# A change to a kernel

A Trainium2 kernel in Tile for eight cores. Each change is traced through the code before it is run; then its result is given, and at the end why.

## The inputs

From the reference program:

~~~python
kernel_name = 'mk_conv_seq_d1_conv_nchw256_150d15'
_drawn_inputs = setup_float32
def setup_float32(seed: int = 0):
    np.random.seed(seed)
    _w = jnp.asarray
    def _rec_inputs():
        import jax
        import jax.numpy as jnp
        _gk = jax.random.key(0)
        x = -7.109e-05 + 0.9999 * jax.random.normal(jax.random.fold_in(_gk, 1), (4, 256, 256, 256), jnp.float32)
        return x
    x = _rec_inputs()
    def _L0_conv_setup():
        import jax, jax.numpy as jnp
        from jax import lax
        import numpy as np
        K = 3
        def _hamming2d():
            return jnp.asarray(np.outer(np.hamming(K), np.hamming(K)), dtype=jnp.float32)
        key = jax.random.key(0)
        k1, k2, k3 = jax.random.split(key, 3)
        B, C, H, W = (4, 256, 256, 256)
        comp = 64
        x = jax.random.normal(k1, (B, C, H, W), dtype=jnp.float32)
        w_comp = jax.random.normal(k2, (comp, C), dtype=jnp.float32) * np.sqrt(2.0 / (C + comp))
        w_gen = jax.random.normal(k3, (K * K, comp, 3, 3), dtype=jnp.float32) * 0.001
        b_gen = jnp.zeros((K * K,), dtype=jnp.float32)
        return {'x': x, 'w_comp': w_comp, 'w_gen': w_gen, 'b_gen': b_gen}
    _L0_conv_all = _L0_conv_setup()
    _L0_conv_in = {k: v for k, v in _L0_conv_all.items() if k in ('w_comp', 'w_gen', 'b_gen', )}
    del _L0_conv_all
    return {
        "x": x,
        "L0_conv_w_comp": _L0_conv_in["w_comp"],
        "L0_conv_w_gen": _L0_conv_in["w_gen"],
        "L0_conv_b_gen": _L0_conv_in["b_gen"],
    }
def setup_float32(seed=0):
    import zlib
    import numpy as np
    out = dict(_drawn_inputs(seed))
    spreads = {'L0_conv_b_gen': (0.0, 0.8)}
    factors = {'L0_conv_w_comp': 8.0, 'L0_conv_w_gen': 8.0}
    for name, (base, spread) in spreads.items():
        noise = np.random.default_rng([zlib.crc32(name.encode()), seed]).standard_normal(out[name].shape)
        drawn = base * np.exp(spread * noise) if base else spread * noise
        out[name] = jnp.asarray(drawn.astype(out[name].dtype))
    for name, factor in factors.items():
        out[name] = (out[name] * factor).astype(out[name].dtype)
    return out
def setup_inputs():
    return {k: jnp.asarray(v).astype(jnp.bfloat16) for k, v in setup_float32(0).items()}
~~~

## The kernel

This version passes the check below.

~~~python
import numpy as np
import ml_dtypes
import concourse.bass as bass
from concourse import mybir
from concourse.libnrt import (
    PhysicalAddress,
    get_dma_mask_from_physical,
    logical_to_physical_core_id,
)
BF = mybir.dt.bfloat16
F32 = mybir.dt.float32
ALU = mybir.AluOpType
ACTF = mybir.ActivationFunctionType
POOL = mybir.EngineType.Pool
H = W = 256
NB = 4
NW = 7
NS = 2
TR, TC = 4, 16
HR, HC = TR + 2, TC + 2
NPX = HR * HC
NT = W // TC
HI = [57 * i % 256 for i in range(9)]
KI = [(9 * h) // 256 for h in HI]
STRIPS = 9 * NB
LROWS = 44
PLANE = LROWS * W
ZW = W + 2
ZU = 69
def input_shard_spec():
    return {}
def _tables():
    zt = np.zeros((128, 8, ZU + 128), np.float32)
    for c in range(8):
        for k in range(9):
            zt[c * 9 + k, c, ZU + (k // 3) * HC + k % 3] = -1.0
    pick = np.zeros((128, 3, 9), np.float32)
    for ky in range(3):
        for kx in range(3):
            for k in range(9):
                p = (ky * 3 + kx) * 9 + k
                pick[p, kx, k] = 1.0
    win = np.hamming(3)
    ham = np.tile(np.outer(win, win).astype(np.float32).reshape(1, 9), (128, 1))
    wrap = np.ones((8, 128, 2), np.float32)
    wrap[1, :, 0] = 0.0
    wrap[7, :, 1] = 0.0
    return zt, pick, ham, wrap
def _low8(mask):
    out = n = 0
    for i in range(16):
        if mask >> i & 1 and n < 8:
            out |= 1 << i
            n += 1
    return out
def _root(arm):
    phys = logical_to_physical_core_id(
        arm.logical - arm.logical % 8, arm.node_id_4, trn_type="TRN2"
    )
    return (
        PhysicalAddress.from_phys(phys, node_id=arm.node_id_4),
        get_dma_mask_from_physical(int(arm) % 128, phys),
    )
def _merge(*jobs):
    live = [[g, 0, n] for g, n in jobs]
    while live:
        job = min(live, key=lambda j: (j[1] + 0.5) / j[2])
        try:
            next(job[0])
            job[1] += 1
        except StopIteration:
            live.remove(job)
        yield
def _chain(*gens):
    for g in gens:
        yield from g
def _run(g):
    for _ in g:
        pass
def kernel(tc, ins, outs):
    nc = tc.nc
    x, out = ins["x"], outs[0]
    wcomp, wgen, bgen = ins["L0_conv_w_comp"], ins["L0_conv_w_gen"], ins["L0_conv_b_gen"]
    zt_np, pick_np, ham_np, wrap_np = _tables()
    eye_np = np.eye(128, dtype=np.float32)
    cat = np.concatenate(
        [eye_np, pick_np.reshape(128, 27), zt_np.reshape(128, -1)], axis=1
    )
    t_cat = nc.inline_tensor(cat.astype(ml_dtypes.bfloat16), name="tcat")
    t_ham = nc.inline_tensor(ham_np, name="tham")
    t_wrap = nc.inline_tensor(wrap_np, name="twrap")
    pid = nc.partition_id()
    xr = x.rearrange("b (h p) r w -> b p h (r w)", h=2)
    orr = out.rearrange("b (h p) r w -> b p h (r w)", h=2)
    planes = [tc.dram_tile([10 * PLANE], BF, name=f"planes{b}") for b in range(NB)]
    with (
        tc.sbuf_pool(name="const", bufs=1) as cp,
        tc.sbuf_pool(name="xin", bufs=3) as xp,
        tc.sbuf_pool(name="work", bufs=2) as wp,
        tc.sbuf_pool(name="xts", bufs=4) as xtp,
        tc.sbuf_pool(name="stage", bufs=3) as sp,
        tc.sbuf_pool(name="tmp", bufs=2) as tp,
        tc.psum_pool(name="pa", bufs=3) as pap,
        tc.psum_pool(name="po", bufs=2) as pop,
        tc.psum_pool(name="p1", bufs=1) as p1,
    ):
        wc = cp.tile([64, 256], BF, name="wc")
        nc.scalar.dma_start(out=wc[:], in_=wcomp[:, :])
        wg = cp.tile([64, 9, 9], BF, name="wg")
        nc.scalar.dma_start(out=wg[:], in_=wgen.rearrange("k o y x -> o k (y x)"))
        consts = cp.tile([128, cat.shape[1]], BF, name="consts")
        n0 = 128 + 27
        nc.scalar.dma_start(out=consts[:, 0:n0], in_=t_cat[:, 0:n0])
        wrapm = cp.tile([128, 2], F32, name="wrapm")
        nc.scalar.dma_start(
            out=wrapm[:],
            in_=t_wrap[bass.ds(pid, 1)].rearrange("o p s -> (o p) s"),
        )
        bias = cp.tile([128, 9], BF, name="bias")
        nc.scalar.dma_start(
            out=bias[:], in_=bgen.rearrange("(o k) -> o k", o=1).to_broadcast([128, 9])
        )
        hamt = cp.tile([128, 9], F32, name="hamt")
        nc.scalar.dma_start(out=hamt[:], in_=t_ham[:, :])
        nc.scalar.dma_start(out=consts[:, n0:], in_=t_cat[:, n0:])
        ident = consts[:, 0:128]
        pick = consts[:, 128:n0].rearrange("p (a k) -> p a k", a=3)
        seltab = consts[:, n0:].rearrange("p (c u) -> p c u", c=8)
        xsb = [cp.tile([128, 2 * HR * W + 2], BF, name=f"xs{i}") for i in range(3)]
        kab = [cp.tile([128, TC, 9], BF, name=f"ka{i}") for i in range(2)]
        xt = [cp.tile([128, 2, NT * NPX + 32], BF, name=f"xt{i}") for i in range(2)]
        zsh = [cp.tile([128, 8 * ZW + 2], BF, name=f"zsh{i}") for i in range(2)]
        zs = cp.tile([128, 48, ZW], BF, name="zs")
        wz = cp.tile([128, 2, 128], BF, name="wz")
        nc.vector.memset(wz[:, :, 81:128], 0.0)
        nc.vector.memset(zs[:, :, W:], 0.0)
        for t in zsh:
            nc.vector.memset(t[:, 0:2], 0.0)
        for t in xt:
            nc.vector.memset(t[:, :, NT * NPX :], 0.0)
        for t in xsb:
            nc.vector.memset(t[:, 0:1], 0.0)
            nc.vector.memset(t[:, 2 * HR * W + 1 :], 0.0)
        for h in range(2):
            pw = p1.tile([128, 81], F32, name="ps")
            nc.tensor.matmul(
                pw[:],
                wc[:, h * 128 : (h + 1) * 128],
                wg[:].rearrange("o k t -> o t k"),
                start=True,
                stop=True,
            )
            nc.vector.tensor_copy(wz[:, h, 0:81], pw[:])
        ring = cp.tile([128, NW, NS, 2048], BF, name="ring")
        count = {"c": 0, "s": 0, "z": 0}
        def evac(flag, dst, src):
            if flag:
                nc.scalar.copy(dst, src)
            else:
                nc.vector.tensor_copy(dst, src)
        def zrows(xtile, n, idx):
            for r0 in range(0, n, 2):
                m = min(2, n - r0)
                pz = pap.tile([128, 2, W], F32, name="pa")
                for h in range(2):
                    nc.tensor.matmul(
                        pz[:, 0:m, :],
                        wz[:, h, :],
                        xtile[:, h, r0 * W : (r0 + m) * W],
                        start=h == 0,
                        stop=h == 1,
                    )
                count["z"] += 1
                evac(True, zs[0:81, idx + r0 : idx + r0 + m, 0:W], pz[0:81, 0:m, :])
                yield
        def shift(eng, idx, n):
            t = zsh[count["c"] % 2]
            count["c"] += 1
            for ky in range(3):
                eng.dma_start(
                    out=t[27 * ky : 27 * ky + 27, 2 : 2 + n * ZW],
                    in_=zs[27 * ky : 27 * ky + 27, idx + ky : idx + ky + n, :].rearrange(
                        "p r w -> p (r w)"
                    ),
                )
            return t
        def softmax(eng, t, n, dst):
            ng = 2 * n
            shp = [128, ng, 9]
            pl = p1.tile(shp, F32, name="pl")
            nc.tensor.matmul(
                pl[:], ident, bias[:].unsqueeze(1).to_broadcast(shp), start=True, stop=False,
                skip_group_check=True,
            )
            for g in range(ng):
                f0 = 1 + (g // 2) * ZW + (g % 2) * 128
                for kx in range(3):
                    nc.tensor.matmul(
                        pl[:, g, :],
                        t[0:81, f0 + kx : f0 + kx + 128],
                        pick[0:81, kx, :],
                        start=False,
                        stop=(g == ng - 1 and kx == 2),
                        skip_group_check=True,
                    )
                if g % 4 == 3:
                    yield
            mx = tp.tile([128, ng], F32, name="mx")
            nc.vector.tensor_reduce(mx[:], pl[:], mybir.AxisListType.X, ALU.max)
            e = tp.tile(shp, F32, name="e")
            nc.vector.tensor_tensor(
                e[:], pl[:], mx[:].unsqueeze(2).to_broadcast(shp), ALU.subtract
            )
            yield
            nc.scalar.activation(e[:], e[:], ACTF.Exp)
            yield
            s1 = tp.tile([128, ng], F32, name="s1")
            nc.vector.tensor_reduce(s1[:], e[:], mybir.AxisListType.X, ALU.add)
            nc.vector.reciprocal(s1[:], s1[:])
            sm = tp.tile([128, n // 4, 9, 8], BF, name="sm")
            nc.vector.tensor_tensor(
                sm[:].rearrange("p a k g -> p a g k"),
                e[:].rearrange("p (a g) k -> p a g k", g=8),
                s1[:]
                .rearrange("p (a g) -> p a g", g=8)
                .unsqueeze(3)
                .to_broadcast([128, n // 4, 8, 9]),
                ALU.mult,
            )
            yield
            pt = p1.tile([72, n // 4, 128], F32, name="ps")
            for a in range(n // 4):
                nc.tensor.matmul(
                    pt[:, a, :],
                    sm[:, a].rearrange("p k g -> p (k g)"),
                    ident,
                    start=True,
                    stop=True,
                )
            st = tp.tile([72, n // 4, 128], BF, name="st")
            nc.scalar.copy(st[:], pt[:])
            for a in range(n // 4):
                eng.dma_start(out=dst(a), in_=st[:, a, :])
            yield
        def plane_ap(b, slot, row):
            d = planes[b]
            return bass.AP(
                tensor=d.tensor,
                offset=d.offset + slot * PLANE + row * W,
                ap=[[PLANE, 9], [128, 8], [1, 128]],
            )
        def tiles(xs, s, res):
            xtile = xt[s]
            base = xs[:, 0:1]
            pitch = NT * NPX + 32
            for h in range(2):
                nc.vector.tensor_copy(
                    xtile[:, h, 0 : NT * NPX].rearrange("p (t r c) -> p t r c", t=NT, r=HR),
                    bass.AP(
                        tensor=base.tensor,
                        offset=base.offset + h * HR * W,
                        ap=[list(base.ap[0]), [TC, NT], [W, HR], [1, HC]],
                    ),
                )
            nc.vector.tensor_copy(
                bass.AP(
                    tensor=xtile[:].tensor,
                    offset=xtile[:].offset,
                    ap=[
                        list(xtile[:].ap[0]),
                        [pitch, 2],
                        [HC, HR],
                        [(NT - 1) * NPX + HC - 1, 2],
                    ],
                ),
                bass.AP(
                    tensor=base.tensor,
                    offset=base.offset + 2,
                    ap=[list(base.ap[0]), [HR * W, 2], [W, HR], [W - 3, 2]],
                ),
            )
            xT = xtp.tile([128, NT, 256], BF, name="xT")
            res.append(xT)
            yield
            for g in range(NT // 2):
                pa = pap.tile([128, 2, 256], F32, name="pa")
                for i in range(2):
                    t = 2 * g + i
                    for h in range(2):
                        nc.tensor.matmul(
                            pa[:, i, h * 128 : (h + 1) * 128],
                            xtile[:, h, t * NPX : t * NPX + 128],
                            ident,
                            start=True,
                            stop=True,
                        )
                evac(g % 4 != 3, xT[0:NPX, 2 * g : 2 * g + 2, :], pa[0:NPX])
                yield
        def weights(ka, res):
            shp = [128, TC, 9]
            kr = tp.tile(shp, F32, name="kr")
            nc.vector.tensor_tensor(
                kr[:], ka[:], hamt[:].unsqueeze(1).to_broadcast(shp), ALU.mult
            )
            s2 = tp.tile([128, TC], F32, name="s2")
            nc.vector.tensor_reduce(s2[:], kr[:], mybir.AxisListType.X, ALU.add)
            nc.vector.tensor_scalar(s2[:], s2[:], 1e-8, None, ALU.add)
            yield
            nc.vector.reciprocal(s2[:], s2[:])
            kn = tp.tile(shp, BF, name="kn")
            nc.vector.tensor_tensor(
                kn[:], kr[:], s2[:].unsqueeze(2).to_broadcast(shp), ALU.mult
            )
            nc.vector.tensor_scalar(kn[:, :, 4], kn[:, :, 4], 2.0, None, ALU.subtract)
            yield
            pt = p1.tile([72, 2, 128], F32, name="ps")
            for a in range(2):
                nc.tensor.matmul(
                    pt[:, a, :],
                    kn[:, 8 * a : 8 * a + 8, :].rearrange("p c k -> p (c k)"),
                    ident,
                    start=True,
                    stop=True,
                )
            kt = tp.tile([72, 2, 128], BF, name="kt")
            nc.vector.tensor_copy(kt[:], pt[:])
            res.append(kt)
            yield
        def combine(xts, kts, emit):
            kt = kts[0]
            kb = wp.tile([128, 2, NT, 64], BF, name="kb")
            for r in range(TR):
                pk = p1.tile([128, TC, 2, NT], F32, name="pk")
                for c in range(TC):
                    off = ZU - (r * HC + c)
                    nc.tensor.matmul(
                        pk[:, c],
                        seltab[0:72, c % 8, off : off + 128],
                        kt[:, c // 8, :].rearrange("p (s r t) -> p s r t", s=2, r=TR)[
                            :, :, r, :
                        ],
                        start=True,
                        stop=True,
                    )
                evac(
                    r % 2,
                    kb[0:NPX, :, :, r * TC : (r + 1) * TC].rearrange("p s t c -> p c s t"),
                    pk[0:NPX],
                )
                yield
            for s in range(2):
                o = sp.tile([128, 2, TR, W], BF, name="o")
                for h in range(2):
                    for g in range(2):
                        po = pop.tile([128, 8, 64], F32, name="po")
                        for i in range(8):
                            t = 8 * g + i
                            nc.tensor.matmul(
                                po[:, i, :],
                                xts[s][0:NPX, t, h * 128 : (h + 1) * 128],
                                kb[0:NPX, s, t, :],
                                start=True,
                                stop=True,
                            )
                        dst = o[:, h, :, g * 128 : (g + 1) * 128].rearrange(
                            "p r (t c) -> p t r c", t=8
                        )
                        evac(h == 0 and g == 0, dst, po[:].rearrange("p t (r c) -> p t r c", r=TR))
                        yield
                emit(s, o)
        with tc.collective(
            replica_groups=[list(range(8))],
            shared_outs=[ring[:]],
            sems=(NW + 1) * NS,
        ) as c:
            recv = [[c.sems[w * NS + s] for s in range(NS)] for w in range(NW)]
            cred = c.sems[NW * NS :]
            c.wait_entry_barrier(synchronizes=[ring[:]])
            with tc.If(pid == 0) as cmp:
                for t in kab:
                    nc.gpsimd.memset(t[:], 0.0)
                nc.gpsimd.memset(zs[:, 5:7, :], 0.0)
                def part1(b):
                    eng = nc.sync
                    xa = xp.tile([128, 2, 8 * W], BF, name="x1")
                    eng.dma_start(out=xa[:, :, 0 : 5 * W], in_=xr[b, :, :, 251 * W : 256 * W])
                    xb = xp.tile([128, 2, 8 * W], BF, name="x1")
                    eng.dma_start(out=xb[:], in_=xr[b, :, :, 0 : 8 * W])
                    xc = xp.tile([128, 2, 8 * W], BF, name="x1")
                    eng.dma_start(out=xc[:, :, 0:W], in_=xr[b, :, :, 8 * W : 9 * W])
                    yield from zrows(xa, 5, 0)
                    yield from zrows(xb, 8, 7)
                    yield from zrows(xc, 1, 15)
                    eng = nc.scalar
                    t0 = shift(eng, 0, 4)
                    t1 = shift(eng, 6, 8)
                    yield from softmax(eng, t0, 4, lambda a: plane_ap(b, 1, 0))
                    yield from softmax(eng, t1, 8, lambda a: plane_ap(b, 0, 4 + 4 * a))
                def where(j, s, u):
                    n = 4 * j + 2 * s + u
                    return n // 4, n % 4, 28 + 57 * (n % 4)
                def prep(j, xts, kts):
                    eng = nc.gpsimd
                    ka = kab[j % 2]
                    for s in range(2):
                        xs = xsb[count["s"] % 3]
                        count["s"] += 1
                        for u in range(2):
                            b, i, h0 = where(j, s, u)
                            eng.dma_start(
                                out=xs[:, 1 : 1 + 2 * HR * W].rearrange(
                                    "p (h f) -> p h f", h=2
                                )[:, :, 3 * u * W : (3 * u + 3) * W],
                                in_=xr[b, :, :, (h0 - 1) * W : (h0 + 2) * W],
                            )
                            lo = (2 * i + 1) * PLANE + i * W
                            q = 64 * s + 3 * NT * u
                            eng.dma_start(
                                out=ka[q : q + NT].rearrange("p c k -> p (c k)"),
                                in_=planes[b][lo : lo + 9 * W].rearrange("(p f) -> p f", p=NT),
                            )
                        yield from tiles(xs, s, xts)
                    yield from weights(ka, kts)
                def own(j):
                    xts, kts = [], []
                    yield from prep(j, xts, kts)
                    def emit(s, o):
                        for u in range(2):
                            b, i, h0 = where(j, s, u)
                            nc.gpsimd.dma_start(
                                out=orr[b, :, :, h0 * W : (h0 + 1) * W], in_=o[:, :, 3 * u, :]
                            )
                    yield from combine(xts, kts, emit)
                def rounds():
                    for k in range(STRIPS):
                        for w in range(NW):
                            b, h0 = k // 9, 4 * w + HI[k % 9]
                            slot = ring[:, w, k % NS]
                            c.wait_inc(recv[w][k % NS], 8, acquire=[slot])
                            nc.sync.dma_start(
                                out=orr[b, :, :, h0 * W : (h0 + TR) * W],
                                in_=slot.rearrange("p (h f) -> p h f", h=2),
                            )
                        if k + NS < STRIPS:
                            c.remote_sem_update_broadcast(
                                cred[k % NS], release=[ring[:, :, k % NS]]
                            )
                            c.wait_inc(cred[k % NS], 2, block_collective=True)
                        yield
                with tc.manual_schedule(engines={mybir.EngineType.SP, POOL}):
                    _run(part1(0))
                    _run(_merge((own(0), 32), (part1(1), 24)))
                    _run(_merge((own(1), 32), (part1(2), 24)))
                    _run(_merge((own(2), 32), (part1(3), 24)))
                    _run(_merge((own(3), 32), (rounds(), 160)))
            with cmp.Else():
                eng = nc.sync
                m = eng.snap((pid + 6) % 7)
                r36 = eng.snap(m * 36)
                x1 = {}
                calc = {}
                def get(name):
                    if name not in calc:
                        if name == "last":
                            nx = eng.snap((m + 1) % 7)
                            v = eng.snap(nx * 36 + 4 * ((nx + 6) // 7))
                        elif name == "prev":
                            v = eng.snap((m * 36 + 255) % 256)
                        elif name == "wrapo":
                            v = nc.scalar.snap((1 - ((pid + 6) % 7) // 6) * PLANE)
                        elif name == "top":
                            v = eng.snap((m * 4 + 2 * ((6 - m) // 6) + 255) % 256)
                        else:
                            v = eng.snap((m * 4 + (HI[4] + 4) - 2 * (m // 6)) % 256)
                        calc[name] = v
                    return calc[name]
                def load1(b, u):
                    if u > 6 or (b, u) in x1:
                        return
                    xa = xp.tile([128, 2, 8 * W], BF, name="x1")
                    row, n = (
                        (get("prev"), 1)
                        if u == 0
                        else (get("last"), 5) if u == 6 else (r36 + 8 * (u - 1), 8)
                    )
                    eng.dma_start(
                        out=xa[:, :, 0 : n * W], in_=xr[b, :, :, bass.ds(row * W, n * W)]
                    )
                    x1[b, u] = (xa, n)
                def zunit(b, u):
                    xa, n = x1[b, u]
                    yield from zrows(xa, n, 0 if u == 0 else 43 if u == 6 else 8 * u - 7)
                    if u == 0:
                        nc.vector.tensor_scalar(
                            zs[0:81, 0, 0:W], zs[0:81, 0, 0:W], wrapm[0:81, 0:1], None, ALU.mult
                        )
                    if u == 6:
                        for d, f in ((41, 43), (42, 40)):
                            nc.vector.tensor_scalar(
                                zs[0:81, d, 0:W],
                                zs[0:81, f, 0:W],
                                wrapm[0:81, 1:2],
                                None,
                                ALU.mult,
                            )
                def write(b, ch):
                    if ch < 5:
                        return lambda a: plane_ap(b, 1, 8 * ch + 4 * a)
                    def dst(a):
                        d = planes[b][bass.ds(get("wrapo") + 40 * W, 8 * PLANE + 4 * W)]
                        return bass.AP(
                            tensor=d.tensor,
                            offset=d.offset,
                            ap=[[PLANE, 9], [128, 8], [1, 128]],
                        )
                    return dst
                shifted = {}
                def piece(b, v):
                    load1(b, v + 2)
                    jobs = []
                    if v <= 6:
                        jobs.append((zunit(b, v), 4))
                    if v >= 3:
                        ch = v - 3
                        n = 8 if ch < 5 else 4
                        jobs.append((softmax(nc.scalar, shifted.pop(ch), n, write(b, ch)), n // 2 + 4))
                    yield from _merge(*jobs)
                    if 2 <= v <= 7:
                        shifted[v - 2] = shift(nc.scalar, *((8 * (v - 2), 8) if v < 7 else (42, 4)))
                def pieces(lst):
                    for b, v in lst:
                        if v == 0:
                            load1(b, 0)
                            load1(b, 1)
                        yield from piece(b, v)
                def loadx(p):
                    xss = []
                    for s in range(2):
                        k = 2 * p + s
                        b, i = k // 9, k % 9
                        xs = xsb[count["s"] % 3]
                        count["s"] += 1
                        xv = xs[:, 1 : 1 + 2 * HR * W].rearrange("p (h f) -> p h f", h=2)
                        lo = 1 if i == 0 else 0
                        hi = 5 if i == 4 else 6
                        eng.dma_start(
                            out=xv[:, :, lo * W : hi * W],
                            in_=xr[
                                b,
                                :,
                                :,
                                bass.ds(m * (4 * W) + (HI[i] - 1 + lo) * W, (hi - lo) * W),
                            ],
                        )
                        if i == 0:
                            eng.dma_start(
                                out=xv[:, :, 0:W], in_=xr[b, :, :, bass.ds(get("top") * W, W)]
                            )
                        if i == 4:
                            eng.dma_start(
                                out=xv[:, :, 5 * W :],
                                in_=xr[b, :, :, bass.ds(get("bot") * W, W)],
                            )
                        xss.append(xs)
                    return xss
                def loadk(p):
                    ka = kab[p % 2]
                    for s in range(2):
                        k = 2 * p + s
                        b, i = k // 9, k % 9
                        o0 = (KI[i] + 1) * PLANE + i * W
                        eng.dma_start(
                            out=ka[64 * s : 64 * s + 64].rearrange("p c k -> p (c k)"),
                            in_=planes[b][o0 : o0 + 36 * W].rearrange("(p f) -> p f", p=64),
                        )
                    return ka
                def emitter(p):
                    def emit(s, o):
                        k = 2 * p + s
                        if k >= NS:
                            c.wait_inc(cred[k % NS], 2, block_collective=True)
                        for arm in tc.SwitchCoreId([POOL], n=128):
                            r = arm.logical % 8
                            if r:
                                pa, mask = _root(arm)
                                c.remote_dma(
                                    ring[:, r - 1, k % NS],
                                    o[:].rearrange("p h r w -> p (h r w)"),
                                    remote_sem=recv[r - 1][k % NS],
                                    pid=pa.pnc,
                                    routing_id=pa.rid,
                                    dma_engine_mask=_low8(mask),
                                )
                    return emit
                with tc.manual_schedule(engines={mybir.EngineType.SP}):
                    load1(0, 1)
                    load1(0, 0)
                    load1(0, 2)
                    xss = {}
                    def first(xts):
                        xss[0] = loadx(0)
                        for s in range(2):
                            yield from tiles(xss[0][s], s, xts)
                    st = {0: ([], [])}
                    _run(_merge((pieces([(0, v) for v in range(6)]), 44)))
                    _run(
                        _merge((pieces([(0, v) for v in range(6, 9)]), 22), (first(st[0][0]), 18))
                    )
                    _run(weights(loadk(0), st[0][1]))
                    xss[1] = loadx(1)
                    slots = {}
                    for b, (lo, hi) in ((1, (0, 3)), (2, (3, 8)), (3, (8, 12))):
                        for v in range(9):
                            slots.setdefault(lo + v * (hi - lo) // 9, []).append((b, v))
                    def prep(p, xs, xts, kts):
                        ka = loadk(p)
                        yield from _merge(
                            (_chain(tiles(xs[0], 0, xts), tiles(xs[1], 1, xts)), 18),
                            (weights(ka, kts), 6),
                        )
                    for p in range(18):
                        jobs = [(combine(st[p][0], st[p][1], emitter(p)), 12)]
                        if p < 17:
                            st[p + 1] = ([], [])
                            jobs.append((prep(p + 1, xss.pop(p + 1), *st[p + 1]), 21))
                        lst = slots.get(p, [])
                        if lst:
                            jobs.append((pieces(lst), 10 * len(lst)))
                        _run(_merge(*jobs))
                        if p + 2 < 18:
                            xss[p + 2] = loadx(p + 2)
                        del st[p]
~~~

## The check

Each version is built for the chip and then run in the instruction-level simulator with its race detector on. The run must end, and the outputs must be finite and agree with the reference within bounds. A version can fail by a data race, a semaphore race, a deadlock, NaN or inf, wrong values, a read of memory that it has not written, or a refusal by the build. The simulator fills memory that was never written with NaN and refuses most reads of bytes that still belong to an earlier tile. Tile gives a tile its slot at its first write; tiles of one tag take their slots in the order in which the code first writes them, while other ready work may be reordered; a deadlock over slots is found when the kernel is built. The race detector takes semaphore waits and drains, with what follows from them, as order. Queue order serves between TensorE's matmuls and transposes, except in the row-tile case below; on another engine it does not order a compute instruction's write after an earlier compute instruction's read, whatever the distance. It also counts as data races, when nothing orders them, two engines on one PSUM bank and 32-partition quadrant, reads included; two matmuls from different row tiles of one tiling mode into one bank and quadrant; and two Pool instructions in which different Q7 cores both read or both write the same 16 partitions, the cores being counted from each operand's start partition. A wait on an engine's compute instruction covers its earlier compute instructions. Most reads of SBUF or PSUM bytes last written under another tensor's name are refused, padding included.

## Change 1, to the kernel above

~~~diff
--- before.py
+++ after.py
@@ -16,6 +16,7 @@
 NB = 4
 NW = 7
 NS = 2
+LAST = (3, 6)
 TR, TC = 4, 16
 HR, HC = TR + 2, TC + 2
 NPX = HR * HC
@@ -38,7 +39,7 @@
     for ky in range(3):
         for kx in range(3):
             for k in range(9):
-                p = (ky * 3 + kx) * 9 + k
+                p = ky * 32 + kx * 9 + k
                 pick[p, kx, k] = 1.0
     win = np.hamming(3)
     ham = np.tile(np.outer(win, win).astype(np.float32).reshape(1, 9), (128, 1))
@@ -95,10 +96,9 @@
     planes = [tc.dram_tile([10 * PLANE], BF, name=f"planes{b}") for b in range(NB)]
     with (
         tc.sbuf_pool(name="const", bufs=1) as cp,
-        tc.sbuf_pool(name="xin", bufs=3) as xp,
         tc.sbuf_pool(name="work", bufs=2) as wp,
         tc.sbuf_pool(name="xts", bufs=4) as xtp,
-        tc.sbuf_pool(name="stage", bufs=3) as sp,
+        tc.sbuf_pool(name="stage", bufs=5) as sp,
         tc.sbuf_pool(name="tmp", bufs=2) as tp,
         tc.psum_pool(name="pa", bufs=3) as pap,
         tc.psum_pool(name="po", bufs=2) as pop,
@@ -127,15 +127,15 @@
         pick = consts[:, 128:n0].rearrange("p (a k) -> p a k", a=3)
         seltab = consts[:, n0:].rearrange("p (c u) -> p c u", c=8)
         xsb = [cp.tile([128, 2 * HR * W + 2], BF, name=f"xs{i}") for i in range(3)]
+        x1b = [cp.tile([128, 2, 8 * W], BF, name=f"x1{i}") for i in range(3)]
         kab = [cp.tile([128, TC, 9], BF, name=f"ka{i}") for i in range(2)]
         xt = [cp.tile([128, 2, NT * NPX + 32], BF, name=f"xt{i}") for i in range(2)]
-        zsh = [cp.tile([128, 8 * ZW + 2], BF, name=f"zsh{i}") for i in range(2)]
-        zs = cp.tile([128, 48, ZW], BF, name="zs")
+        zb = cp.tile([128, 46 * ZW + 2], BF, name="zb")
+        zrow = zb[:, 2:].rearrange("p (r w) -> p r w", w=ZW)
         wz = cp.tile([128, 2, 128], BF, name="wz")
-        nc.vector.memset(wz[:, :, 81:128], 0.0)
-        nc.vector.memset(zs[:, :, W:], 0.0)
-        for t in zsh:
-            nc.vector.memset(t[:, 0:2], 0.0)
+        nc.vector.memset(wz[:], 0.0)
+        nc.vector.memset(zrow[:, :, W:], 0.0)
+        nc.vector.memset(zb[:, 0:2], 0.0)
         for t in xt:
             nc.vector.memset(t[:, :, NT * NPX :], 0.0)
         for t in xsb:
@@ -150,7 +150,10 @@
                 start=True,
                 stop=True,
             )
-            nc.vector.tensor_copy(wz[:, h, 0:81], pw[:])
+            nc.vector.tensor_copy(
+                wz[:, h, 0:96].rearrange("p (y j) -> p y j", y=3)[:, :, 0:27],
+                pw[:].rearrange("p (y j) -> p y j", y=3),
+            )
         ring = cp.tile([128, NW, NS, 2048], BF, name="ring")
         count = {"c": 0, "s": 0, "z": 0}
         def evac(flag, dst, src):
@@ -158,7 +161,17 @@
                 nc.scalar.copy(dst, src)
             else:
                 nc.vector.tensor_copy(dst, src)
-        def zrows(xtile, n, idx):
+        def put(pz, i, n, d, row, mask=None):
+            p = slice(32 * d, 32 * d + (27 if d == 2 else 32))
+            dst, src = zrow[p, row : row + n, 0:W], pz[p, i : i + n, :]
+            if mask is not None:
+                if count["z"] % 5 < 3:
+                    nc.scalar.activation(dst, src, ACTF.Copy, scale=wrapm[p, mask : mask + 1])
+                else:
+                    nc.vector.tensor_scalar(dst, src, wrapm[p, mask : mask + 1], None, ALU.mult)
+                return
+            evac(count["z"] % 5 < 3, dst, src)
+        def zrows(xtile, n, first, spans):
             for r0 in range(0, n, 2):
                 m = min(2, n - r0)
                 pz = pap.tile([128, 2, W], F32, name="pa")
@@ -171,20 +184,24 @@
                         stop=h == 1,
                     )
                 count["z"] += 1
-                evac(True, zs[0:81, idx + r0 : idx + r0 + m, 0:W], pz[0:81, 0:m, :])
+                for rlo, rhi, tlo, thi, base, mask in spans:
+                    for d in range(3):
+                        rows = [
+                            r
+                            for r in range(first + r0, first + r0 + m)
+                            if rlo <= r <= rhi and tlo <= r + 1 - d <= thi
+                        ]
+                        if rows:
+                            put(
+                                pz,
+                                rows[0] - first - r0,
+                                len(rows),
+                                d,
+                                base + rows[0] + 1 - d,
+                                mask,
+                            )
                 yield
-        def shift(eng, idx, n):
-            t = zsh[count["c"] % 2]
-            count["c"] += 1
-            for ky in range(3):
-                eng.dma_start(
-                    out=t[27 * ky : 27 * ky + 27, 2 : 2 + n * ZW],
-                    in_=zs[27 * ky : 27 * ky + 27, idx + ky : idx + ky + n, :].rearrange(
-                        "p r w -> p (r w)"
-                    ),
-                )
-            return t
-        def softmax(eng, t, n, dst):
+        def softmax(eng, row, n, dst, res):
             ng = 2 * n
             shp = [128, ng, 9]
             pl = p1.tile(shp, F32, name="pl")
@@ -193,12 +210,12 @@
                 skip_group_check=True,
             )
             for g in range(ng):
-                f0 = 1 + (g // 2) * ZW + (g % 2) * 128
+                f0 = 1 + (row + g // 2) * ZW + (g % 2) * 128
                 for kx in range(3):
                     nc.tensor.matmul(
                         pl[:, g, :],
-                        t[0:81, f0 + kx : f0 + kx + 128],
-                        pick[0:81, kx, :],
+                        zb[0:91, f0 + kx : f0 + kx + 128],
+                        pick[0:91, kx, :],
                         start=False,
                         stop=(g == ng - 1 and kx == 2),
                         skip_group_check=True,
@@ -228,6 +245,8 @@
                 ALU.mult,
             )
             yield
+            res.append((eng, sm, n, dst))
+        def spread(eng, sm, n, dst):
             pt = p1.tile([72, n // 4, 128], F32, name="ps")
             for a in range(n // 4):
                 nc.tensor.matmul(
@@ -368,34 +387,44 @@
                         evac(h == 0 and g == 0, dst, po[:].rearrange("p t (r c) -> p t r c", r=TR))
                         yield
                 emit(s, o)
+        m = nc.sync.snap((pid + 6) % 7)
+        r36 = nc.sync.snap(m * 36)
+        rprev = nc.sync.snap((m * 36 + 255) % 256)
+        x1 = {}
+        for u, row, n in ((1, r36, 8), (0, rprev, 1), (2, r36 + 8, 8)):
+            xa = x1b[u]
+            nc.sync.dma_start(
+                out=xa[:, :, 0 : n * W], in_=xr[0, :, :, bass.ds(row * W, n * W)]
+            )
+            x1[0, u] = (xa, n)
         with tc.collective(
             replica_groups=[list(range(8))],
             shared_outs=[ring[:]],
-            sems=(NW + 1) * NS,
+            sems=(NW + 2) * NS,
         ) as c:
             recv = [[c.sems[w * NS + s] for s in range(NS)] for w in range(NW)]
-            cred = c.sems[NW * NS :]
+            cred = [c.sems[(NW + a) * NS : (NW + a + 1) * NS] for a in range(2)]
             c.wait_entry_barrier(synchronizes=[ring[:]])
             with tc.If(pid == 0) as cmp:
                 for t in kab:
                     nc.gpsimd.memset(t[:], 0.0)
-                nc.gpsimd.memset(zs[:, 5:7, :], 0.0)
+                nc.gpsimd.memset(zrow[:, 3:7, :], 0.0)
                 def part1(b):
-                    eng = nc.sync
-                    xa = xp.tile([128, 2, 8 * W], BF, name="x1")
+                    eng = nc.gpsimd
+                    xa = x1b[0]
                     eng.dma_start(out=xa[:, :, 0 : 5 * W], in_=xr[b, :, :, 251 * W : 256 * W])
-                    xb = xp.tile([128, 2, 8 * W], BF, name="x1")
+                    xb = x1b[1]
                     eng.dma_start(out=xb[:], in_=xr[b, :, :, 0 : 8 * W])
-                    xc = xp.tile([128, 2, 8 * W], BF, name="x1")
+                    xc = x1b[2]
                     eng.dma_start(out=xc[:, :, 0:W], in_=xr[b, :, :, 8 * W : 9 * W])
-                    yield from zrows(xa, 5, 0)
-                    yield from zrows(xb, 8, 7)
-                    yield from zrows(xc, 1, 15)
-                    eng = nc.scalar
-                    t0 = shift(eng, 0, 4)
-                    t1 = shift(eng, 6, 8)
-                    yield from softmax(eng, t0, 4, lambda a: plane_ap(b, 1, 0))
-                    yield from softmax(eng, t1, 8, lambda a: plane_ap(b, 0, 4 + 4 * a))
+                    yield from zrows(xa, 5, 251, [(251, 255, 252, 255, -252, None)])
+                    yield from zrows(xb, 8, 0, [(0, 8, 0, 7, 6, None)])
+                    yield from zrows(xc, 1, 8, [(0, 8, 0, 7, 6, None)])
+                    res = []
+                    yield from softmax(eng, 0, 4, lambda a: plane_ap(b, 1, 0), res)
+                    yield from spread(*res.pop())
+                    yield from softmax(eng, 6, 8, lambda a: plane_ap(b, 0, 4 + 4 * a), res)
+                    yield from spread(*res.pop())
                 def where(j, s, u):
                     n = 4 * j + 2 * s + u
                     return n // 4, n % 4, 28 + 57 * (n % 4)
@@ -441,33 +470,34 @@
                                 out=orr[b, :, :, h0 * W : (h0 + TR) * W],
                                 in_=slot.rearrange("p (h f) -> p h f", h=2),
                             )
-                        if k + NS < STRIPS:
-                            c.remote_sem_update_broadcast(
-                                cred[k % NS], release=[ring[:, :, k % NS]]
-                            )
-                            c.wait_inc(cred[k % NS], 2, block_collective=True)
+                            if k + NS < STRIPS and w in LAST:
+                                a = LAST.index(w)
+                                lo = 0 if a == 0 else LAST[0] + 1
+                                c.remote_sem_update_broadcast(
+                                    cred[a][k % NS], release=[ring[:, lo : w + 1, k % NS]]
+                                )
+                                c.wait_inc(cred[a][k % NS], 2, block_collective=True)
                         yield
-                with tc.manual_schedule(engines={mybir.EngineType.SP, POOL}):
+                with tc.manual_schedule():
+                    ring_rounds = rounds()
                     _run(part1(0))
-                    _run(_merge((own(0), 32), (part1(1), 24)))
-                    _run(_merge((own(1), 32), (part1(2), 24)))
-                    _run(_merge((own(2), 32), (part1(3), 24)))
-                    _run(_merge((own(3), 32), (rounds(), 160)))
+                    _run(_merge((own(0), 40), (part1(1), 24)))
+                    rest = _chain(
+                        _merge((own(1), 40), (part1(2), 24)),
+                        _merge((own(2), 40), (part1(3), 24)),
+                        own(3),
+                    )
+                    _run(_merge((rest, 170), (ring_rounds, 20)))
             with cmp.Else():
                 eng = nc.sync
-                m = eng.snap((pid + 6) % 7)
-                r36 = eng.snap(m * 36)
-                x1 = {}
                 calc = {}
                 def get(name):
                     if name not in calc:
                         if name == "last":
                             nx = eng.snap((m + 1) % 7)
                             v = eng.snap(nx * 36 + 4 * ((nx + 6) // 7))
-                        elif name == "prev":
-                            v = eng.snap((m * 36 + 255) % 256)
                         elif name == "wrapo":
-                            v = nc.scalar.snap((1 - ((pid + 6) % 7) // 6) * PLANE)
+                            v = (1 - ((pid + 6) % 7) // 6) * PLANE
                         elif name == "top":
                             v = eng.snap((m * 4 + 2 * ((6 - m) // 6) + 255) % 256)
                         else:
@@ -477,9 +507,9 @@
                 def load1(b, u):
                     if u > 6 or (b, u) in x1:
                         return
-                    xa = xp.tile([128, 2, 8 * W], BF, name="x1")
+                    xa = x1b[(7 * b + u) % 3]
                     row, n = (
-                        (get("prev"), 1)
+                        (rprev, 1)
                         if u == 0
                         else (get("last"), 5) if u == 6 else (r36 + 8 * (u - 1), 8)
                     )
@@ -489,20 +519,15 @@
                     x1[b, u] = (xa, n)
                 def zunit(b, u):
                     xa, n = x1[b, u]
-                    yield from zrows(xa, n, 0 if u == 0 else 43 if u == 6 else 8 * u - 7)
                     if u == 0:
-                        nc.vector.tensor_scalar(
-                            zs[0:81, 0, 0:W], zs[0:81, 0, 0:W], wrapm[0:81, 0:1], None, ALU.mult
-                        )
-                    if u == 6:
-                        for d, f in ((41, 43), (42, 40)):
-                            nc.vector.tensor_scalar(
-                                zs[0:81, d, 0:W],
-                                zs[0:81, f, 0:W],
-                                wrapm[0:81, 1:2],
-                                None,
-                                ALU.mult,
-                            )
+                        spans = [(-1, -1, 0, 39, 0, 0)]
+                    elif u == 5:
+                        spans = [(32, 39, 0, 39, 0, None), (39, 39, 40, 43, 2, 1)]
+                    elif u == 6:
+                        spans = [(40, 40, 0, 39, 0, 1), (40, 44, 40, 43, 2, None)]
+                    else:
+                        spans = [(0, 39, 0, 39, 0, None)]
+                    yield from zrows(xa, n, 8 * u - 8 if u else -1, spans)
                 def write(b, ch):
                     if ch < 5:
                         return lambda a: plane_ap(b, 1, 8 * ch + 4 * a)
@@ -514,24 +539,27 @@
                             ap=[[PLANE, 9], [128, 8], [1, 128]],
                         )
                     return dst
-                shifted = {}
+                pend = []
                 def piece(b, v):
-                    load1(b, v + 2)
                     jobs = []
+                    if pend:
+                        jobs.append((spread(*pend.pop()), 1))
                     if v <= 6:
                         jobs.append((zunit(b, v), 4))
-                    if v >= 3:
+                    if 3 <= v <= 8:
                         ch = v - 3
                         n = 8 if ch < 5 else 4
-                        jobs.append((softmax(nc.scalar, shifted.pop(ch), n, write(b, ch)), n // 2 + 4))
+                        row = 8 * ch if ch < 5 else 42
+                        e2 = nc.gpsimd if b == 0 else eng
+                        jobs.append((softmax(e2, row, n, write(b, ch), pend), n // 2 + 3))
                     yield from _merge(*jobs)
-                    if 2 <= v <= 7:
-                        shifted[v - 2] = shift(nc.scalar, *((8 * (v - 2), 8) if v < 7 else (42, 4)))
+                    load1(b, v + 3)
                 def pieces(lst):
                     for b, v in lst:
                         if v == 0:
+                            load1(b, 1)
                             load1(b, 0)
-                            load1(b, 1)
+                            load1(b, 2)
                         yield from piece(b, v)
                 def loadx(p):
                     xss = []
@@ -577,41 +605,49 @@
                 def emitter(p):
                     def emit(s, o):
                         k = 2 * p + s
-                        if k >= NS:
-                            c.wait_inc(cred[k % NS], 2, block_collective=True)
-                        for arm in tc.SwitchCoreId([POOL], n=128):
-                            r = arm.logical % 8
-                            if r:
-                                pa, mask = _root(arm)
-                                c.remote_dma(
-                                    ring[:, r - 1, k % NS],
-                                    o[:].rearrange("p h r w -> p (h r w)"),
-                                    remote_sem=recv[r - 1][k % NS],
-                                    pid=pa.pnc,
-                                    routing_id=pa.rid,
-                                    dma_engine_mask=_low8(mask),
-                                )
+                        for a in range(2):
+                            if k >= NS:
+                                c.wait_inc(cred[a][k % NS], 2, block_collective=True)
+                            for arm in tc.SwitchCoreId([POOL], n=128):
+                                r = arm.logical % 8
+                                if r and (r - 1 > LAST[0]) == bool(a):
+                                    pa, mask = _root(arm)
+                                    c.remote_dma(
+                                        ring[:, r - 1, k % NS],
+                                        o[:].rearrange("p h r w -> p (h r w)"),
+                                        remote_sem=recv[r - 1][k % NS],
+                                        pid=pa.pnc,
+                                        routing_id=pa.rid,
+                                        dma_engine_mask=_low8(mask),
+                                    )
                     return emit
-                with tc.manual_schedule(engines={mybir.EngineType.SP}):
-                    load1(0, 1)
-                    load1(0, 0)
-                    load1(0, 2)
+                with tc.manual_schedule(engines={mybir.EngineType.SP, POOL}):
                     xss = {}
                     def first(xts):
-                        xss[0] = loadx(0)
                         for s in range(2):
                             yield from tiles(xss[0][s], s, xts)
                     st = {0: ([], [])}
-                    _run(_merge((pieces([(0, v) for v in range(6)]), 44)))
+                    _run(pieces([(0, v) for v in range(6)]))
+                    xss[0] = loadx(0)
+                    _run(pieces([(0, v) for v in range(6, 8)]))
                     _run(
-                        _merge((pieces([(0, v) for v in range(6, 9)]), 22), (first(st[0][0]), 18))
-                    )
-                    _run(weights(loadk(0), st[0][1]))
+                        _merge(
+                            (tiles(xss[0][0], 0, st[0][0]), 9),
+                            (_chain(spread(*pend.pop())), 1),
+                        )
+                    )
+                    ka0 = loadk(0)
                     xss[1] = loadx(1)
-                    slots = {}
+                    _run(
+                        _merge(
+                            (tiles(xss[0][1], 1, st[0][0]), 9),
+                            (weights(ka0, st[0][1]), 6),
+                        )
+                    )
+                    slots = {0: [(0, 8), (0, 9)]}
                     for b, (lo, hi) in ((1, (0, 3)), (2, (3, 8)), (3, (8, 12))):
-                        for v in range(9):
-                            slots.setdefault(lo + v * (hi - lo) // 9, []).append((b, v))
+                        for v in range(10):
+                            slots.setdefault(lo + v * (hi - lo) // 10, []).append((b, v))
                     def prep(p, xs, xts, kts):
                         ka = loadk(p)
                         yield from _merge(
@@ -625,7 +661,9 @@
                             jobs.append((prep(p + 1, xss.pop(p + 1), *st[p + 1]), 21))
                         lst = slots.get(p, [])
                         if lst:
-                            jobs.append((pieces(lst), 10 * len(lst)))
+                            jobs.append((pieces(lst), 11 * len(lst)))
+                        if p == 0:
+                            _run(jobs.pop(0)[0])
                         _run(_merge(*jobs))
                         if p + 2 < 18:
                             xss[p + 2] = loadx(p + 2)
~~~

### Trace

1. The hunks in order:
 - `LAST = (3, 6)` splits the seven senders into two credit groups.
 - `pick` moves to rows `ky * 32 + kx * 9 + k`.
 - The `xin` pool goes, replaced by const tiles `x1b`; `stage` goes from 3 to 5.
 - `zsh` and `zs` become one `zb` of 46 * 258 + 2 elements, viewed as `zrow`; `wz` is zeroed whole, then filled in three blocks of 27.
 - `put` and the new `zrows` write the row-shifted copies directly, and `shift` goes.
 - `softmax` is split, with `spread` doing the transpose and store.
 - Three x1 loads move ahead of the collective.
 - `sems=(NW + 2) * NS` and `cred` becomes `cred[a][slot]`.
 - `rounds`, `emitter`, both `manual_schedule` calls, the piece schedule and `slots` change.

2. Space, per partition. `x1b` is 3 * 8192 bytes, as `xin` was. `zsh` frees 8264 bytes. `zs` at 24768 becomes `zb` at 23740. Two more `o` tiles add 8192. The net is about 1100 bytes fewer, and no PSUM tag changes.

3. Does the new weight packing agree with `pick`? `pw` column (ky*3+kx)*9+k goes to `wz` column 32*ky + 9*kx + k. `pick` uses the same row, at most 64+18+8 = 90, inside `zb[0:91]`. Columns 27..31 and 59..63 are zero in `wz`, and `put` copies 32 partitions for d = 0 and 1. Every partition below 91 is therefore finite, and `pick` is zero in the gaps.

4. Rows of `zrow` on a worker.
 - Unit 0 has r = -1, so only d=0, t=0 is written, with mask 0.
 - Unit 1 has r = 0..7: d=0 writes t 1..8, d=1 writes 0..7, d=2 writes 0..6.
 - Unit 5 has r = 32..39: d=0 reaches t=39, and r=39 also writes t=40 at row 42 with mask 1.
 - Unit 6: r=40, d=2 writes t=39 with mask 1; rows 40..44 fill the rest of t 40..43 at rows 42..45.

 Chunk 4 reads rows 32..39 in piece 7, after unit 6 in piece 6. Chunk 5 reads 42..45. The edge columns come from `nc.vector.memset(zrow[:, :, W:], 0.0)` and `zb[:, 0:2]`. The largest read ends at 1 + 45*258 + 128 + 2 + 128 = 11869, inside 11870.

5. Core 0. Rows 251..255 with base -252 fill 0..3, and t=255 at d=2 is left to the memset of rows 3:7. Rows 0..8 with base 6 fill 6..13, and t=0 at d=0 is left to the same memset. Both missing neighbours are image edges, so zero is right.

6. Are the operands in `put` legal? Starts are partitions 0, 32 and 64; the source is PSUM, the destination SBUF bf16, and the scale pointer sits on the same partitions. One `pz` goes to one engine, since `count["z"]` is fixed during the loop. This closes.

7. `x1b` reuse. The slot is `(7 * b + u) % 3`. For b=0, unit 3 reuses slot 0 and is loaded at the end of piece 0, after `zunit` read it. For b=1, units 1, 0, 2 take slots 2, 1, 0, whose last users (units 5, 4, 6 of b=0) are traced earlier. Tile orders each reload after those readers.

8. Are planes written before `loadk` reads them? `loadk(0)` needs rows up to 36; `spread` of chunk 4 (rows 32..39) runs in the merge before it. `loadk(1)` needs up to row 38. `loadk(2)` reads strip i=5, rows 5..40, and needs chunk 5, stored by piece (0,9) at p=0 while `loadk(2)` is traced at p=1. For b=1 the pieces end at p=2 and the first read is in prep at p=3; b=2 ends at 7 against 8, b=3 at 11 against 12. No read is early.

9. Slots. `sm` has two buffers: one pending, one being written, and the next piece spreads the pending one. `ps` is filled and drained between yields in both `weights` and `spread`. `pl` has one user at a time. Step 9 finds no circular wait.

10. Credits, counts. The root broadcasts on `cred[0][k % 2]` after w=3 and on `cred[1][k % 2]` after w=6, for k = 0..33. Each worker runs `c.wait_inc(cred[a][k % NS], 2, block_collective=True)` for both a and k = 2..35. That is 34 of each, so the totals balance and no wait starves.

11. Credits, order. Is a second increment of one credit semaphore on one worker ordered after that worker's wait for the first? In the earlier code, round k+2 collected all seven sends before its credit, and each sender had waited for round k's credit first. Now take slot 0, k = 0, and core 5 (w = 4). The root's round 0 raises `cred[0][0]` by 2, which core 5 awaits before message 2. The root's next raise of `cred[0][0]` is in round 2, after w=3. By then it has received message 2 only from cores 1..4, and message 1 from core 5.

 Core 5 sends message 1 before it reaches `wait_inc(cred[0][0], 2)` for message 2. Cores 1..4 need nothing from core 5 to send message 2. The second increment can therefore reach core 5 while its first wait is still open.

12. Does another line close it? The root's own `wait_inc` after the broadcast shows the root's copy only, not core 5's. The `cred[1]` handshake of round 1 shows that core 5 sent message 1, again before the wait in question. The mirrored case also holds: cores 1..4 send message 2 in the a=0 arm and only then wait on `cred[1][0]`. The root's second `cred[1][0]` needs just that send, so it too is unordered with the wait. Two increments from different rounds can meet one wait, and at later k too as long as the root still raises that credit.

13. Would data be lost? Core 5's actual send also waits on `cred[1]`, whose next raise needs core 5's own message 2, so its ring slot is protected. Cores 1..4 are protected by `cred[0]` likewise. The ring contents look right; the exposure is in the semaphores alone, on waits of the group that is not sending.

14. Weighing. The row shifting, planes and buffers close. The one fault is structural: every worker waits on both credit groups, while each group's next credit depends on its own members, or on sends made before the wait. It holds on every schedule in the ordering sense, though the implementation of `wait_inc` is not printed, and a purely cumulative count from one sender might be accepted. The forecast is a semaphore race.

Verdict before the run: it fails with a semaphore race (chance of passing: 27 in 100).

### Result

The version failed with a semaphore race.

~~~text
concourse.bass_interp.WorkerRaceCondition: Worker process crashed during simulation: 2 (exit code 1), 3 (exit code 1), 4 (exit code 1), 5 (exit code 1), 6 (exit code 1), 7 (exit code 1), 8 (exit code 1)
Worker 2 raised bass_rust.SemaphoreRace: core 0 (I-963) increments semaphore 117:collective_16_88 from 2 to 4 and is ordered neither after Pool (I-27304)'s wait for it >= 2 nor after core 0 (I-826) (incremented it to 2), which that wait counted: on hardware it may land first and be what that wait saw instead.
(The other workers' errors are in this exception's `raised`, and on stderr.)
~~~

## Trying a fix

Steps 11 and 12 found it: Worker 2's Pool wait for semaphore 117 >= 2 is still open to core 0's I-963, 2 to 4. A repair must put a later message from every worker between a wait and that semaphore's reuse; three credit slots per group do so.

~~~diff
--- before.py
+++ after.py
@@ -18,4 +18,5 @@
 NS = 2
 LAST = (3, 6)
+NQ = NS + 1
 TR, TC = 4, 16
 HR, HC = TR + 2, TC + 2
@@ -401,8 +402,10 @@
             replica_groups=[list(range(8))],
             shared_outs=[ring[:]],
-            sems=(NW + 2) * NS,
+            sems=NW * NS + 2 * NQ,
         ) as c:
             recv = [[c.sems[w * NS + s] for s in range(NS)] for w in range(NW)]
-            cred = [c.sems[(NW + a) * NS : (NW + a + 1) * NS] for a in range(2)]
+            cred = [
+                c.sems[NW * NS + a * NQ : NW * NS + (a + 1) * NQ] for a in range(2)
+            ]
             c.wait_entry_barrier(synchronizes=[ring[:]])
             with tc.If(pid == 0) as cmp:
@@ -475,7 +478,7 @@
                                 lo = 0 if a == 0 else LAST[0] + 1
                                 c.remote_sem_update_broadcast(
-                                    cred[a][k % NS], release=[ring[:, lo : w + 1, k % NS]]
+                                    cred[a][k % NQ], release=[ring[:, lo : w + 1, k % NS]]
                                 )
-                                c.wait_inc(cred[a][k % NS], 2, block_collective=True)
+                                c.wait_inc(cred[a][k % NQ], 2, block_collective=True)
                         yield
                 with tc.manual_schedule():
@@ -608,5 +611,5 @@
                         for a in range(2):
                             if k >= NS:
-                                c.wait_inc(cred[a][k % NS], 2, block_collective=True)
+                                c.wait_inc(cred[a][(k - NS) % NQ], 2, block_collective=True)
                             for arm in tc.SwitchCoreId([POOL], n=128):
                                 r = arm.logical % 8
~~~

Credit k + 3 of group 0 follows credit k + 2 of group 1, hence message k + 2 from cores 5..7, sent after their wait for credit k. Credit k + 3 of group 1 follows message k + 3 from cores 1..4, likewise after it. Each slot gets 12, 11 and 11 raises on both sides. The collective now takes 20 semaphores instead of 18. A second fault hidden by the race remains the main risk. Chance of passing: 85 in 100.

The patched version passed the check.

The run confirms that the patched version passes the check; it was not run on a chip. The patch cures the fault: the third slot gives each reuse a real order after every worker's earlier wait. The split credits stay, at the price of two more semaphores. The sentence before the run that a repair must put a later message from every worker between a wait and the reuse is too strict: order after the raise that the wait counted also serves, and a core that does not wait in between needs no such message. So another place to mend is `emitter`, where a worker could block on the credit of its own group alone and only declare the other group's count, which is then waited for in full at the end of the kernel; no run tried that.

## Why change 1 failed

The rule is the message's own: a raise that a wait did not count has to be ordered after that wait, or after the raise that the wait counted. Before the change one credit followed all seven receives, so each core's message k+2, sent after its wait, preceded the next raise.

On a chip only the checker objects: the exposed wait belongs to the group that does not send, the count only rises in the printed lines, and each core's own group credit still guards its ring slot.

The trace in hindsight. The forecast of a semaphore race was right, and steps 11 and 12 decided it. Step 12's mirrored case is likely the reported pair. The workers that crashed are numbered 2 to 8 and the cores that wait in `emitter` are 1 to 7, so Worker 2 is most likely core 1, which sends in group 0 and is exposed on `cred[1]`. This is inferred from the worker numbers, and the message's `collective_16_88` agrees, since `cred[1][0]` is `c.sems[16]`. Recounted: 34 credits per group, rows 42 to 45, 11869 inside 11870, and 1100 bytes fewer all hold. Step 14 left open whether "a purely cumulative count from one sender might be accepted"; the message settles that it is not. Step 13's finding that ring contents are safe agrees with the printed waits; no chip run shows it (not run). The patched version passed with the row shifting, planes and buffers as they were, which agrees with the steps that closed them.

To carry over. When one credit signal is split by sender group while every core still waits on all groups, check that each reuse of a credit semaphore is ordered, on every waiting core, after that core's earlier wait on it or after the raise which that wait counted. A send that the core makes after the wait, and that the next credit needs, is one way to get this order.
